# Expert-routing intermediates moved into a PSUM bank, with matching rescheduling of Pool and TensorE work in the FFN loop

A Trainium2 kernel in raw Bass, reviewed for correctness before it was run.

## The reference

~~~python
import numpy as np
import jax
import jax.numpy as jnp
def _softmax(x, axis=-1):
    return jax.nn.softmax(x, axis=axis)
def _gelu(x):
    return jax.nn.gelu(x, approximate=True)
def _silu(x):
    return jax.nn.silu(x)
def _sigmoid(x):
    return jax.nn.sigmoid(x)
def _layernorm(x, axis=-1, eps=1e-05):
    m = jnp.mean(x, axis=axis, keepdims=True)
    v = jnp.var(x, axis=axis, keepdims=True)
    return (x - m) / jnp.sqrt(v + eps)
def _scatter_add(tgt, idx, src, axis=0):
    return tgt.at[idx].add(src)
def _segment_sum(src, seg, n):
    return jax.ops.segment_sum(src, seg, n)
kernel_name = 'mk_seq_preln_d1_jaxref_r8_2adf8d'
def setup_inputs(seed: int=0):
    np.random.seed(seed)
    _w = jnp.asarray
    def _L0_attn_setup():
        import jax, jax.numpy as jnp
        import numpy as np
        B, S, E, H, W = (4, 256, 128, 16, 128)
        HD = E // H
        key = jax.random.key(seed)
        ks = jax.random.split(key, 5)
        scale = 1.0 / np.sqrt(E)
        x = jax.random.normal(ks[0], (B, S, E), dtype=jnp.float32)
        w_in = jax.random.uniform(ks[1], (3 * E, E), dtype=jnp.float32, minval=-scale, maxval=scale)
        b_in = jnp.zeros((3 * E,), dtype=jnp.float32)
        w_out = jax.random.uniform(ks[2], (E, E), dtype=jnp.float32, minval=-scale, maxval=scale)
        b_out = jnp.zeros((E,), dtype=jnp.float32)
        return {'x': x, 'w_in': w_in, 'b_in': b_in, 'w_out': w_out, 'b_out': b_out}
    _L0_attn_in = _L0_attn_setup()
    def _L0_ffn_setup():
        import jax, jax.numpy as jnp
        import numpy as np
        HIDDEN = 128
        INTER = 64
        N_EXPERTS = 16
        N_GROUP = 4
        TOPK_GROUP = 2
        TOP_K = 4
        SCALING = 2.5
        def _gate(x_flat, gate_w, e_bias):
            logits = x_flat @ gate_w.T
            scores = jax.nn.sigmoid(logits)
            scores_for_choice = scores + e_bias[None, :]
            T = x_flat.shape[0]
            per_group = N_EXPERTS // N_GROUP
            grouped = scores_for_choice.reshape(T, N_GROUP, per_group)
            top2, _ = jax.lax.top_k(grouped, 2)
            group_scores = top2.sum(-1)
            _, group_idx = jax.lax.top_k(group_scores, TOPK_GROUP)
            group_mask = jax.nn.one_hot(group_idx, N_GROUP, dtype=jnp.float32).sum(1) > 0
            score_mask = jnp.repeat(group_mask, per_group, axis=-1)
            tmp_scores = jnp.where(score_mask, scores_for_choice, 0.0)
            _, topk_idx = jax.lax.top_k(tmp_scores, TOP_K)
            topk_weight = jnp.take_along_axis(scores, topk_idx, axis=1)
            topk_weight = topk_weight / (topk_weight.sum(-1, keepdims=True) + 1e-20)
            topk_weight = topk_weight * SCALING
            return (topk_idx, topk_weight)
        key = jax.random.key(seed)
        ks = jax.random.split(key, 8)
        B, S = (2, 256)
        hidden_states = jax.random.normal(ks[0], (B, S, HIDDEN), dtype=jnp.float32)
        gate_w = jax.random.normal(ks[1], (N_EXPERTS, HIDDEN), dtype=jnp.float32) * 0.02
        e_bias = jnp.zeros((N_EXPERTS,), dtype=jnp.float32)
        gate_proj = jax.random.normal(ks[2], (N_EXPERTS, INTER, HIDDEN), dtype=jnp.float32) * 0.02
        up_proj = jax.random.normal(ks[3], (N_EXPERTS, INTER, HIDDEN), dtype=jnp.float32) * 0.02
        down_proj = jax.random.normal(ks[4], (N_EXPERTS, HIDDEN, INTER), dtype=jnp.float32) * 0.02
        shared_gate_w = jax.random.normal(ks[5], (INTER, HIDDEN), dtype=jnp.float32) * 0.02
        shared_up_w = jax.random.normal(ks[6], (INTER, HIDDEN), dtype=jnp.float32) * 0.02
        shared_down_w = jax.random.normal(ks[7], (HIDDEN, INTER), dtype=jnp.float32) * 0.02
        return {'hidden_states': hidden_states, 'gate_w': gate_w, 'e_bias': e_bias, 'gate_proj': gate_proj, 'up_proj': up_proj, 'down_proj': down_proj, 'shared_gate_w': shared_gate_w, 'shared_up_w': shared_up_w, 'shared_down_w': shared_down_w}
    _L0_ffn_in = _L0_ffn_setup()
    _d = {'L0_attn_x': _L0_attn_in['x'], 'L0_attn_w_in': _L0_attn_in['w_in'], 'L0_attn_b_in': _L0_attn_in['b_in'], 'L0_attn_w_out': _L0_attn_in['w_out'], 'L0_attn_b_out': _L0_attn_in['b_out'], 'L0_ffn_gate_w': _L0_ffn_in['gate_w'], 'L0_ffn_e_bias': _L0_ffn_in['e_bias'], 'L0_ffn_gate_proj': _L0_ffn_in['gate_proj'], 'L0_ffn_up_proj': _L0_ffn_in['up_proj'], 'L0_ffn_down_proj': _L0_ffn_in['down_proj'], 'L0_ffn_shared_gate_w': _L0_ffn_in['shared_gate_w'], 'L0_ffn_shared_up_w': _L0_ffn_in['shared_up_w'], 'L0_ffn_shared_down_w': _L0_ffn_in['shared_down_w']}
    _x0 = _d['L0_attn_x']
    _d['L0_attn_x'] = jax.random.normal(jax.random.fold_in(jax.random.key(seed), 1), (32, 256, 128), dtype=_x0.dtype)
    del _x0
    return _d
def reference(L0_attn_x, L0_attn_w_in, L0_attn_b_in, L0_attn_w_out, L0_attn_b_out, L0_ffn_gate_w, L0_ffn_e_bias, L0_ffn_gate_proj, L0_ffn_up_proj, L0_ffn_down_proj, L0_ffn_shared_gate_w, L0_ffn_shared_up_w, L0_ffn_shared_down_w):
    def _L0_attn_ref(x, w_in, b_in, w_out, b_out):
        import jax, jax.numpy as jnp
        import numpy as np
        B, S, E, H, W = (4, 256, 128, 16, 128)
        HD = E // H
        b, s, e = x.shape
        qkv = x @ w_in.T + b_in
        q, k, v = jnp.split(qkv, 3, axis=-1)
        q = q.reshape(b, s, H, HD).transpose(0, 2, 1, 3)
        k = k.reshape(b, s, H, HD).transpose(0, 2, 1, 3)
        v = v.reshape(b, s, H, HD).transpose(0, 2, 1, 3)
        scores = jnp.einsum('bhqd,bhkd->bhqk', q, k) / jnp.sqrt(jnp.asarray(HD, x.dtype))
        i = jnp.arange(s)[:, None]
        j = jnp.arange(s)[None, :]
        allowed = (j <= i) & (j >= i - W)
        scores = jnp.where(allowed[None, None], scores, jnp.asarray(-1000000000.0, x.dtype))
        attn = jax.nn.softmax(scores, axis=-1)
        out = jnp.einsum('bhqk,bhkd->bhqd', attn, v)
        out = out.transpose(0, 2, 1, 3).reshape(b, s, e)
        return out @ w_out.T + b_out
    def _L0_ffn_ref(hidden_states, gate_w, e_bias, gate_proj, up_proj, down_proj, shared_gate_w, shared_up_w, shared_down_w):
        import jax, jax.numpy as jnp
        import numpy as np
        HIDDEN = 128
        INTER = 64
        N_EXPERTS = 16
        N_GROUP = 4
        TOPK_GROUP = 2
        TOP_K = 4
        SCALING = 2.5
        def _gate(x_flat, gate_w, e_bias):
            logits = x_flat @ gate_w.T
            scores = jax.nn.sigmoid(logits)
            scores_for_choice = scores + e_bias[None, :]
            T = x_flat.shape[0]
            per_group = N_EXPERTS // N_GROUP
            grouped = scores_for_choice.reshape(T, N_GROUP, per_group)
            top2, _ = jax.lax.top_k(grouped, 2)
            group_scores = top2.sum(-1)
            _, group_idx = jax.lax.top_k(group_scores, TOPK_GROUP)
            group_mask = jax.nn.one_hot(group_idx, N_GROUP, dtype=jnp.float32).sum(1) > 0
            score_mask = jnp.repeat(group_mask, per_group, axis=-1)
            tmp_scores = jnp.where(score_mask, scores_for_choice, 0.0)
            _, topk_idx = jax.lax.top_k(tmp_scores, TOP_K)
            topk_weight = jnp.take_along_axis(scores, topk_idx, axis=1)
            topk_weight = topk_weight / (topk_weight.sum(-1, keepdims=True) + 1e-20)
            topk_weight = topk_weight * SCALING
            return (topk_idx, topk_weight)
        B, S, H = hidden_states.shape
        x = hidden_states.reshape(-1, H)
        T = x.shape[0]
        topk_idx, topk_weight = _gate(x, gate_w, e_bias)
        g = jnp.einsum('th,eih->eti', x, gate_proj)
        u = jnp.einsum('th,eih->eti', x, up_proj)
        inter = jax.nn.silu(g) * u
        expert_out = jnp.einsum('eti,ehi->eth', inter, down_proj)
        sel = expert_out[topk_idx, jnp.arange(T)[:, None]]
        y = jnp.einsum('tkh,tk->th', sel, topk_weight)
        y = y.reshape(B, S, H)
        sg = hidden_states @ shared_gate_w.T
        su = hidden_states @ shared_up_w.T
        shared_out = jax.nn.silu(sg) * su @ shared_down_w.T
        return y + shared_out
    x = L0_attn_x
    x = x + _L0_attn_ref(_layernorm(x, axis=-1), L0_attn_w_in, L0_attn_b_in, L0_attn_w_out, L0_attn_b_out)
    x = x + _L0_ffn_ref(_layernorm(x, axis=-1), L0_ffn_gate_w, L0_ffn_e_bias, L0_ffn_gate_proj, L0_ffn_up_proj, L0_ffn_down_proj, L0_ffn_shared_gate_w, L0_ffn_shared_up_w, L0_ffn_shared_down_w)
    return x
_drawn_inputs = setup_inputs
def setup_inputs(seed=0):
    import zlib
    import numpy as np
    out = dict(_drawn_inputs(seed))
    spreads = {'L0_attn_b_in': (0.0, 0.1), 'L0_attn_b_out': (0.0, 0.1), 'L0_ffn_e_bias': (0.0, 0.8)}
    factors = {'L0_ffn_gate_w': 8.0,
     'L0_ffn_gate_proj': 8.0,
     'L0_ffn_up_proj': 8.0,
     'L0_ffn_down_proj': 8.0,
     'L0_ffn_shared_gate_w': 8.0,
     'L0_ffn_shared_up_w': 8.0,
     'L0_ffn_shared_down_w': 8.0}
    for name, (base, spread) in spreads.items():
        noise = np.random.default_rng([zlib.crc32(name.encode()), seed]).standard_normal(out[name].shape)
        drawn = base * np.exp(spread * noise) if base else spread * noise
        out[name] = jnp.asarray(drawn.astype(out[name].dtype))
    for name, factor in factors.items():
        out[name] = (out[name] * factor).astype(out[name].dtype)
    return out
~~~

## The kernel before

This version passed the check below.

Parts that the change does not touch are left out, as marked.

~~~python
import math
import concourse.bass as bass
from concourse import mybir
from contextlib import ExitStack
FP32 = mybir.dt.float32
F32R = mybir.dt.float32r
BF16 = mybir.dt.bfloat16
FP16 = mybir.dt.float16
ALU = mybir.AluOpType
ACT = mybir.ActivationFunctionType
AX = mybir.AxisListType
EPS = 1e-5
MASKED = -1e30
MAX_UNIT = 1024.0
def build_block(nc, x, w_in, b_in, w_out, b_out, gate_w, e_bias, gate_proj, up_proj, down_proj,
                sh_gate, sh_up, sh_down, out):
    P = 128
    B, S, E = x.shape
    H, HD = 16, 8
    NE, I = gate_proj.shape[0], gate_proj.shape[1]
    TOK = 2 * S
    NT = TOK // P
    STEPS = B * S // TOK
    G, C = 4, 4
    KB = 32
    NB = S // KB
    WIN = 160
    SCALE = float(HD) ** -0.5
    TB = 64
    NKB = S // TB
    PAIRS = H // 2
    UNITS = 2 * (C + 1)
    PARTS = [slice(0, 4, 2), slice(0, 4, 3), slice(1, 3, 1)]
    QCOLS = [min(3 * TB, S - TB * m) for m in range(NKB)]
    KEY_BANKS = [[4, 5, 6, 0], [7, 3, 2, 1]]
    PADDED = 2
    KEYWIN = {}
    BANK_COLS = []
    for bank, blocks in enumerate(KEY_BANKS):
        at = 0
        for n in blocks:
            width = min(WIN, KB * (n + 1))
            KEYWIN[n] = (bank, at, KB * (n + 1) - width, width)
            at += width + (KB if n == PADDED else 0)
        BANK_COLS.append(at)
    CHUNKS = [n // KB for n in BANK_COLS]
    ENDS = (KEYWIN[3][1] + KEYWIN[3][3] - 2 * KB, 3 * KB)
    NCH = sum(CHUNKS)
    x_t = x.rearrange("b s e -> (b s) e").rearrange("(i t p) e -> i p t e", p=P, t=NT)
    out_t = out.rearrange("b s e -> (b s) e").rearrange("(i t p) e -> i p t e", p=P, t=NT)
    x1_d = nc.dram_tensor("x1_scratch", [STEPS, P, NT * E], FP32).ap()
    hl_d = nc.dram_tensor("qk_scratch", [2, 4, P, TOK], FP16).ap()
    wt_d = nc.dram_tensor("weight_scratch", [2, NE, TOK], FP32).ap()
    mx_d = nc.dram_tensor("max_scratch", [2, P, KB], FP16).ap()
    ctx = ExitStack()
    with ctx:
        def sb(name, shape, dt):
            return ctx.enter_context(nc.sbuf_tensor(name, shape, dt))
        def pb(name, shape, dt):
            return ctx.enter_context(nc.psum_tensor(name, shape, dt))
        def sem(name):
            return ctx.enter_context(nc.semaphore(name))
# ... lines 63 to 85 left out
        xhat = sb("xhat", [P, NT, E], FP32)
        xres = [sb(f"xres{p}", [P, NT, E], FP32) for p in range(2)]
        xT = sb("xT", [P, TOK], FP32)
        hl = sb("hl", [P, 2, 2, TOK], FP16)
        qdiag = sb("qdiag", [P, 2 * NB, C, KB], FP16)
        stacks = [sb(f"stacks{p}", [P, NE // 2 * TOK], FP32) for p in range(2)]
        qkstack = [t[:, 0:2 * G * TOK // 2].bitcast(FP16).rearrange("p (n g t) -> p n g t", n=2, g=G) for t in stacks]
        vdiag = [t[:, 2 * G * TOK // 2:NE // 2 * TOK].rearrange("p (n k) -> p n k", k=32) for t in stacks]
        spread = [t[:, :].rearrange("p (n t) -> p n t", t=TOK) for t in stacks]
        chunkmax = sb("chunkmax", [P, G, NCH], FP32)
        rowmax = sb("rowmax", [P, G, NB], FP32)
        rowmax16 = sb("rowmax16", [P, G * NB], FP16)
        rowmaxT = [sb(f"rowmaxT{b}", [P, KB], FP16) for b in range(2)]
        probs = [sb(f"probs{n}", [P, 512], FP32) for n in range(PAIRS)]
        tails = [sb(f"tails{n}", [P, 4 * TB], FP32) for n in range(2)]
        attT = sb("attT", [P, 2 * S], FP32)
        rden = sb("rden", [P, 2 * G * C], FP32)
        att = sb("att", [P, 2, P], FP32)
        attTn = sb("attTn", [P, 2 * P], FP32)
        x1 = [sb(f"x1_{p}", [P, NT, E], FP32) for p in range(2)]
        NP = NE // 2
        TOPK, SCALING = 4, 2.5
        CUT = -1.0
        DVE_OPS = 24
        UNIT = (1.0 + math.exp(-CUT)) / 2.0
        FILLER, TAKEN = -3e38, 3e38
        wgu_raw = sb("wgu_raw", [P, 2 * NP, E], FP32)
        wsh_raw = sb("wsh_raw", [P, E], FP32)
        wr_raw = sb("wr_raw", [NE, E], FP32)
        wd_raw = sb("wd_raw", [P, NE, I], FP32)
        wds_raw = sb("wds_raw", [P, I], FP32)
        bias = sb("bias", [P, NE], FP32)
        whigh = sb("whigh", [P, 2 * NP + 1, P], F32R)
        wlow = sb("wlow", [P, 2 * NP + 1, P], F32R)
        wrt = sb("wrt", [P, 2, NE], F32R)
        WHOLE = (5, 7)
        SPLIT = [p for p in range(NP) if p not in WHOLE]
        wd_high = sb("wd_high", [P, NP, E], F32R)
        wd_low = sb("wd_low", [P, NP, E], F32R)
        wd = sb("wd", [P, max(1, len(WHOLE)), E], FP32)
        product_high = [sb(f"product_high{n}", [P, TOK], F32R) for n in range(3)]
        product_low = [sb(f"product_low{n}", [P, TOK], F32R) for n in range(3)]
        wds = sb("wds", [I, E], FP32)
        xh = [sb(f"xh{p}", [P, TOK], F32R) for p in range(3)]
        xl = [sb(f"xl{p}", [P, TOK], F32R) for p in range(3)]
        logit = sb("logit", [P, NT, NE], FP32)
        below = sb("below", [P, NT, NE], FP32)
        over = sb("over", [P, NT, NE], FP32)
        inverse = sb("inverse", [P, NT, NE], FP32)
        tanh_over = sb("tanh_over", [P, NT, NE], FP32)
        choice_copy = sb("choice_copy", [P, NT, NE], FP32)
        pair_sums = sb("pair_sums", [P, NT * 4, 6], FP32)
        group = sb("group", [P, NT, 4], FP32)
        later = sb("later", [P, 4, 4], FP32)
        at_least = sb("at_least", [P, NT, 4, 4], FP32)
        beats = sb("beats", [P, NT, 4, 4], FP32)
        wins = sb("wins", [P, NT, 4], FP32)
        masked0 = sb("masked0", [P, NT, NE + 8 - TOPK], FP32)
        needles = sb("needles", [P, NT, 8], FP32)
        replaced = sb("replaced", [P, NT, NE + 8 - TOPK], FP32)
        picked = sb("picked", [P, NT, NE], FP32)
        chosen = sb("chosen", [P, NT, NE], FP32)
        total = sb("total", [P, NT], FP32)
        total1 = sb("total1", [P, NT], FP32)
        share = sb("share", [P, NT], FP32)
        weight = sb("weight", [P, NE, NT], FP32)
        weightQ = [sb(f"weightQ{p}", [P, NE * NT], FP32) for p in range(2)]
        silu = [probs[n][:, :] for n in (0, 1)]
        weighted = [probs[n][:, :] for n in (2, 3)]
        inter = [probs[n][:, :] for n in (4, 5, 6)]
        assert (NP + 1) % 3 == 0
        yT = probs[7][:, :]
        result = [sb(f"result{p}", [P, NT, E], FP32) for p in range(2)]
        ps_max2 = pb("ps_max", [P, 2, 512], FP32)
        ps_max = [ps_max2[:, n, :] for n in range(2)]
        ps_sc2 = pb("ps_sc", [P, 2, 512], FP32)
        ps_sc = [ps_sc2[:, n, :] for n in range(2)]
        ps_att = pb("ps_att", [P, 512], FP32)
        ps_a = pb("ps_a", [P, 512], FP32)
        ps_b = pb("ps_b", [P, 512], FP32)
        ps_c = pb("ps_c", [P, 512], FP32)
        product = ps_b[:, :]
        ROUTE = NT * 2 * NE
        score = ps_a[:, 0:NT * NE].rearrange("p (t n) -> p t n", t=NT)
        choice = ps_a[:, NT * NE:2 * NT * NE].rearrange("p (t n) -> p t n", t=NT)
        silu_below = ps_a[:, ROUTE:ROUTE + NT * NE].rearrange("p (t n) -> p t n", t=NT)
        masked = ps_a[:, ROUTE + NT * NE:ROUTE + 2 * NT * NE].rearrange("p (t n) -> p t n", t=NT)
        exceeds = ps_a[:, ROUTE + 2 * NT * NE:ROUTE + 3 * NT * NE].rearrange("p (t g e) -> p t g e", t=NT, g=4)
        reaches = ps_a[:, ROUTE + 3 * NT * NE:ROUTE + 4 * NT * NE].rearrange("p (t g e) -> p t g e", t=NT, g=4)
        rival = ps_a[:, ROUTE + 4 * NT * NE:ROUTE + 4 * NT * NE + NT * 4].rearrange("p (t g) -> p t g", t=NT)
        w_loaded = sem("w_loaded")
        brow_done = sem("brow_done")
        brow_ready = sem("brow_ready")
        bqk_done = sem("bqk_done")
        bqk_ready = sem("bqk_ready")
        b_loaded = sem("b_loaded")
        bo_loaded = sem("bo_loaded")
        const_ready = sem("const_ready")
        ident_ready = sem("ident_ready")
        rows_ready = sem("rows_ready")
        consts_ready = sem("consts_ready")
        ffn_consts_ready = sem("ffn_consts_ready")
        cleared = sem("cleared")
        stacks_copied = sem("stacks_copied")
        rstd_ready = sem("rstd_ready")
        wt_done = sem("wt_done")
        wt_ready = sem("wt_ready")
        bv_ready = sem("bv_ready")
        cvec_done = sem("cvec_done")
        cvec_ready = sem("cvec_ready")
        buffers_ready = [sem(f"buffers_ready{p}") for p in range(2)]
        x_loaded = [sem(f"x_loaded{p}") for p in range(2)]
        pool_chain = sem("pool_chain")
        dve_chain = sem("dve_chain")
        stats_ready = sem("stats_ready")
        dve_passed = sem("dve_passed")
        sp_passed = sem("sp_passed")
        xhat_ready = sem("xhat_ready")
        xres_ready = sem("xres_ready")
        xtr_done = sem("xtr_done")
        xT_ready = sem("xT_ready")
        qk_done = sem("qk_done")
        high_ready = sem("high_ready")
        low_ready = sem("low_ready")
        qdiag_ready = sem("qdiag_ready")
        v_done = sem("v_done")
        vdiag_ready = sem("vdiag_ready")
        split_stored = [sem(f"split_stored{p}") for p in range(2)]
        consts2_ready = sem("consts2_ready")
        qk_loaded = [sem(f"qk_loaded{p}") for p in range(2)]
        max_full = sem("max_full")
        max_free = sem("max_free")
        rowmax_ready = sem("rowmax_ready")
        max_stored = [sem(f"max_stored{b}") for b in range(2)]
        max_loaded = [sem(f"max_loaded{b}") for b in range(2)]
# ... lines 221 to 252 left out
        silu_ready = sem("silu_ready")
        gated_ready = sem("gated_ready")
        down_done = sem("down_done")
        weighted_ready = sem("weighted_ready")
# ... lines 257 to 263 left out
        WEIGHT_BANKS = [(("router",), NE), (("sh",), P)] + [(("gu", n), 4 * P) for n in range(0, 2 * NP, 4)]
        WEIGHT_BANKS.insert(4, (("x", 1), TOK))
        WEIGHT_BANKS.append((("x", 2), TOK))
        BANK_OF_X = {1: 4, 2: len(WEIGHT_BANKS) - 1}
        WEIGHT_BANKS += [(("down", n), 4 * P) for n in range(0, NP, 4)]
        N_SPLIT = len(WEIGHT_BANKS)
# ... lines 270 to 292 left out
        FIRST_MAXIMA = (1, 3, 5)
        def max_banks(d, u):
            return ps_sc2 if d == 0 and u in FIRST_MAXIMA else ps_max2
        def after(engine, semaphore, value):
            if value > 0:
# ... lines 298 to 300 left out
        BODIES = range(-1, STEPS + 2)
# ... lines 302 to 439 left out
        def _(pool):
# ... lines 441 to 516 left out
                    pool.wait_ge(const_ready, made())
                    select(edges2[rows, 1, :], ALU.is_ge, 0, [[-1, TB]], MASKED, 1).then_inc(const_ready, 1)
                    pool.wait_ge(const_ready, made())
                pool.sem_inc(consts2_ready, 1)
            def ffn_constants():
                nc.gpsimd.memset(masked0[:, :, :], FILLER).then_inc(const_ready, 1)
                pool.wait_ge(const_ready, made())
                nc.gpsimd.memset(needles[:, :, :], FILLER).then_inc(const_ready, 1)
                pool.wait_ge(const_ready, made())
                nc.gpsimd.memset(later[:, :, :], 1.0).then_inc(const_ready, 1)
                pool.wait_ge(const_ready, made())
                select(later[:, :, :], ALU.is_ge, -1, [[-1, 4], [1, 4]], 0.0, 0).then_inc(const_ready, 1)
                pool.wait_ge(const_ready, made())
                pool.sem_inc(ffn_consts_ready, 1)
            for i in range(STEPS):
                residual(i)
                if i == 0:
                    other_constants()
                layer_norm(i + 1)
                if i == 0:
                    ffn_constants()
            layer_norm(STEPS + 1)
            layer_norm(STEPS + 2)
            def scale_weight(d):
                if not valid(d):
                    return
                pool.wait_ge(share_ready, d + 1)
                after(pool, weightQ_ready, d)
                nc.gpsimd.tensor_tensor(weight[:, :, :].rearrange("p n t -> p t n"), chosen[:, :, :],
                                        share[:, :].unsqueeze(2).to_broadcast([P, NT, NE]), ALU.mult
                                        ).then_inc(weight_ready, 1)
            def weigh(d, p):
                n = (NP + 1) * d + p
                if p % (NP // 2) == 0:
                    pool.wait_ge(spread_loaded[d % 2][p // (NP // 2)], 32 * (d // 2 + 1))
                pool.wait_ge(silu_ready, n + 1)
                after(pool, gated_ready, n - 1 if p >= 2 else n - 2)
                nc.gpsimd.tensor_tensor(weighted[p % 2], silu[n % 2], spread[d % 2][:, p, :], ALU.mult
                                        ).then_inc(weighted_ready, 1)
            scale_weight(0)
            scale_weight(1)
            for d in range(STEPS):
                more = d + 3 < STEPS
                for p in range(NP):
                    weigh(d, p)
                    if p == 1 and more:
                        inverse_deviation(STEPS + d + 3)
                    if p == 2 and more:
                        centre(STEPS + d + 3)
                    if p == 3 and more:
                        normalise(STEPS + d + 3)
                scale_weight(d + 2)
        @block.scalar
        def _(act):
            def transpose_out(d):
                if not valid(d):
                    return
                act.wait_ge(xtr_done, d + 1)
                after(act, qk_done, 2 * d)
                after(act, v_done, 4 * d)
                nc.scalar.copy(xT[:, :], ps_a[:, :]).then_inc(xT_ready, 1)
            def high_part(d, n):
                if not valid(d):
                    return
                after(act, split_stored[1 - d % 2], 32 * ((d + 1) // 2))
                if n == 1:
                    after(act, max_full, 8 * d)
                act.wait_ge(qk_done, 2 * d + n + 1)
                act.wait_ge(bqk_ready, 1)
                nc.scalar.activation(hl[:, 0, n, :], (ps_b, ps_c)[n][:, :], ACT.Identity, bias=bqk[:, n:n + 1]
                                     ).then_inc(high_ready, 1)
            def spread_v(d):
                if not valid(d):
                    return
                act.wait_ge(buffers_ready[d % 2], 1)
                act.wait_ge(v_done, 4 * d + 4)
                after(act, pv_done, 6 * (d - 1))
                src = ps_a[:, :].rearrange("p (t n e d) -> p t n e d", t=NT, n=PAIRS, e=2)
                for a in range(2):
                    for e in range(2):
                        dst = vdiag[d % 2][TB * e:TB * e + TB, :, 16 * e:16 * e + HD]
                        dst = dst.rearrange("p (t a n) d -> p t a n d", a=2, n=PAIRS)
                        last = nc.scalar.copy(dst[:, :, a], src[TB * a:TB * a + TB, :, :, e, :])
                last.then_inc(vdiag_ready, 1)
            def exps(d, u):
                if not valid(d):
                    return
                b, r = u // (C + 1), u % (C + 1)
                after(act, pv_done, 6 * d + 3 * b + (r // 2 - 2 if r < C else 0))
                for s in range(2):
                    act.wait_ge(sc_full, 2 * UNITS * d + 2 * u + s + 1)
                    dst = probs[2 * r + s] if r < C else tails[s]
                    nc.scalar.activation(dst[:, :], ps_sc[s][:, 0:dst.shape[1]], ACT.Exp, scale=SCALE
                                         ).then_inc(probs_ready, 1)
            def take_att(d, b):
                if not valid(d):
                    return
# ... lines 614 to 668 left out
            def high_x(d):
# ... lines 670 to 672 left out
                if d >= 3:
                    act.wait_ge(g_done, (NP + 1) * (d - 2))
                nc.scalar.copy(xh[d % 3][:, :], (ps_att if d >= 3 else ps_a)[:, :]).then_inc(xh_ready, 1)
            def scores_of_experts(d):
                if not valid(d):
# ... lines 678 to 682 left out
            def silus(d, p):
                n = (NP + 1) * d + p
                act.wait_ge(g_done, n + 1)
                before = n - 2
                if before >= 0 and before % (NP + 1) < NP:
                    act.wait_ge(weighted_ready, NP * (before // (NP + 1)) + before % (NP + 1) + 1)
                elif before >= 0:
                    act.wait_ge(gated_ready, before + 1)
                rows = slice(0, P) if p < NP else slice(0, I)
                nc.scalar.activation(silu[n % 2][rows, :], ps_max[n % 2][rows, :], ACT.Silu).then_inc(silu_ready, 1)
            def high_product(d, p):
                if p not in SPLIT:
                    return
                n = (NP + 1) * d + p
                act.wait_ge(gated_ready, n + 1)
                after(act, down_done, n - 2)
                nc.scalar.copy(product_high[p % 3][:, :], product).then_inc(product_high_ready, 1)
# ... lines 700 to 736 left out
            for d in range(STEPS):
                if d > 0:
                    high_x(d + 2)
                for p in range(NP + 1):
                    silus(d, p)
                    if p > 0:
                        high_product(d, p - 1)
                    if p == 2 and d > 0:
                        take_y(d - 1)
                    if p == 3:
# ... lines 747 to 749 left out
        def _(dve):
# ... lines 751 to 879 left out
            def low_x(d):
                if not valid(d):
                    return
                dve.wait_ge(xh_ready, max(1, d - 1))
                tt(xl[d % 3][:, :], (ps_att if d >= 3 else ps_a)[:, :], xh[d % 3][:, :].bitcast(FP32), ALU.subtract
                   ).then_inc(xl_ready, 1)
            def sum_logits(d):
                dve.wait_ge(logit_done, d + 1)
                nc.vector.tensor_reduce(logit[:, :, :],
                                        ps_a[:, 0:NT * 2 * NE].rearrange("p (t a n) -> p t n a", t=NT, a=2),
                                        AX.X, ALU.add).then_inc(route_dve, 1)
            def clip(d):
                dve.wait_ge(route_dve, DVE_OPS * d + 1)
                nc.vector.tensor_scalar(below[:, :, :], logit[:, :, :], CUT, None, ALU.min).then_inc(route_dve, 1)
                nc.vector.tensor_scalar(over[:, :, :], logit[:, :, :], CUT, None, ALU.max).then_inc(clipped_ready, 1)
            def invert(d):
                dve.wait_ge(route_dve, DVE_OPS * d + 2)
# ... lines 897 to 967 left out
            def shares(d):
                dve.wait_ge(route_dve, DVE_OPS * d + 22)
                nc.vector.tensor_reduce(total[:, :], chosen[:, :, :], AX.X, ALU.add).then_inc(route_dve, 1)
                dve.wait_ge(route_dve, DVE_OPS * d + 23)
                nc.vector.tensor_scalar(total1[:, :], total[:, :], 1e-20 / UNIT, 1.0 / SCALING, ALU.add, ALU.mult
                                        ).then_inc(route_dve, 1)
                dve.wait_ge(route_dve, DVE_OPS * d + 24)
# ... lines 975 to 982 left out
            def gate(d, p):
# ... lines 984 to 989 left out
                else:
                    after(dve, down_done, n - 2)
                    dst = inter[p % 3]
                tt(dst, weighted[p % 2], ps_sc[n % 2][:, :], ALU.mult).then_inc(gated_ready, 1)
            def low_product(d, p):
                if p not in SPLIT:
# ... lines 996 to 998 left out
            def gate_shared(d):
# ... lines 1000 to 1002 left out
                tt(inter[NP % 3][0:I, :], silu[n % 2][0:I, :], ps_max[n % 2][I:2 * I, :], ALU.mult
                   ).then_inc(gated_ready, 1)
            def add_y(d):
                p = d % 2
# ... lines 1007 to 1069 left out
            for d in range(STEPS):
                route, more = d + 2 < STEPS, d + 3 < STEPS
                if d > 0:
                    low_x(d + 2)
                gate(d, 0)
                if more:
                    tile_statistics(STEPS + d + 3, 0)
                low_product(d, 0)
                gate(d, 1)
                transpose_weights(d + 1)
                if more:
                    tile_statistics(STEPS + d + 3, 1)
                low_product(d, 1)
                if more:
                    join_statistics(STEPS + d + 3)
                gate(d, 2)
# ... lines 1086 to 1125 left out
        def _(pe):
            mm = nc.tensor.matmul
            def transpose_x(d):
# ... lines 1129 to 1132 left out
                for t in range(NT):
                    last = nc.tensor.transpose(ps_a[:, t * P:(t + 1) * P], xhat[:, t, :], ident[:, :])
                last.then_inc(xtr_done, 1)
            def project_qk(d, n):
# ... lines 1137 to 1146 left out
            def project_v(d, t):
                if not valid(d):
                    return
                pe.wait_ge(xT_ready, d + 1)
                mm(ps_a[:, t * P:(t + 1) * P], xT[:, t * P:(t + 1) * P], wT[:, 2, :], start=True, stop=True
                   ).then_inc(v_done, 1)
            def masks(ps, h, windows, rows, pos):
                L = repeat[rows, :]
                for at, width, n, first, last_ in windows:
                    if n == 3 and not first:
                        dst = ps[h][:, at:at + n * width].rearrange("p (n w) -> p n w", n=n)[:, :, KB:2 * KB]
                        src = edges[rows, 1, :].unsqueeze(1).to_broadcast([32, n, KB])
                    elif first and last_:
                        dst = ps[h][:, at:at + n * width].rearrange("p (n w) -> p n w", n=n)
                        dst = dst.rearrange("p n (a k) -> p n a k", k=KB)[:, :, 0:width // KB:4, :]
# ... lines 1162 to 1169 left out
            def score_maxima(d, u):
# ... lines 1171 to 1182 left out
                for k, n in enumerate(KEY_BANKS[h]):
                    _, at, key0, width = KEYWIN[n]
                    span = width + (KB if n == PADDED else 0)
                    for m in range(2):
                        g = 2 * pair + m
                        rows = slice(32 * g, 32 * g + 32)
                        mm(banks[:, m, at:at + span], qdiag[rows, b * NB + n, :, :].rearrange("p c k -> p (c k)"),
                           hl[rows, 0, 1, b * S + key0:b * S + key0 + span],
                           start=(k == 0), stop=False, skip_group_check=True, tile_position=(32 * g, 0))
                    if width == WIN and windows and windows[-1][3]:
                        windows[-1][2] += 1
                    else:
                        windows.append([at, width, 1, width == WIN and n >= 4, True])
                if h == 1:
                    windows = windows[:1] + [[ENDS[0], ENDS[1], 3, False, True]]
# ... lines 1198 to 1202 left out
            def mask2(s, cols, edge):
                rows = slice(TB * s, TB * s + TB)
                n = (cols.stop - cols.start) // TB
                return mm(ps_sc[s][:, cols].rearrange("p (n k) -> p n k", n=n),
                          repeat2[rows, :, :].rearrange("p e k -> p (e k)"),
                          edges2[rows, edge, :].unsqueeze(1).to_broadcast([TB, n, TB]),
                          start=False, stop=True, skip_group_check=True, tile_position=(TB * s, 0))
            def scores(d, u):
# ... lines 1211 to 1218 left out
                after(pe, probs_ready, 2 * UNITS * d + 2 * u)
                if d == 0 and u == 0:
                    pe.wait_ge(max_free, 6)
                pieces = [(j, m) for m in range(NKB - 1)] if j < C else [(jj, NKB - 1) for jj in range(C)]
                for at, (jj, m) in enumerate(pieces):
                    q0 = b * S + TB * m
                    for r in range(C):
                        s, e = r // 2, r % 2
                        rows = slice(32 * r, 32 * r + 32)
                        dst = ps_sc[s][TB * e:TB * e + TB, :].rearrange("p (n k) -> p n k", k=TB)
                        dst = dst[:, at::NKB - 1, :][:, 0:QCOLS[m] // TB, :] if j < C else dst[:, at:at + 1, :]
                        mm(dst, qkstack[p][rows, 1, jj, q0:q0 + TB],
# ... lines 1231 to 1240 left out
            def attend(d, b, half):
# ... lines 1242 to 1244 left out
                pe.wait_ge(probs_ready, 2 * UNITS * d + 2 * (b * (C + 1) + 2 * half + 2))
                if b == 0 and half == 0:
                    pe.wait_ge(vdiag_ready, d + 1)
                if half == 0:
                    after(pe, attT_ready, 2 * d + b)
                for m in range(NKB - 1):
                    n = QCOLS[m] // TB
                    for x in range(4):
                        pair = 4 * half + x
                        last = mm(ps_att[32 * x:32 * x + 32, half * S + TB * m:half * S + TB * m + QCOLS[m]
                                         ].rearrange("p (n k) -> p n k", k=TB),
                                  vdiag[p][:, (b * NKB + m) * PAIRS + pair, :],
                                  probs[pair][:, :].rearrange("p (n k) -> p n k", k=TB)[:, m::NKB - 1, :][:, 0:n, :],
                                  start=(half == 0 and m == 0), stop=(m == NKB - 2), skip_group_check=True,
                                  tile_position=(0, 32 * x))
                last.then_inc(pv_done, 1)
# ... lines 1261 to 1361 left out
            def transpose_weight(n):
                what, bank = WEIGHT_BANKS[n][0], ps_max[n % 2]
                if n >= 2:
                    pe.wait_ge(fw_high, n - 1)
                    pe.wait_ge(fw_low, min(n - 1, N_SPLIT))
                if what[0] == "gu":
                    for t in range(4):
                        last = nc.tensor.transpose(bank[:, t * P:(t + 1) * P], wgu_raw[:, what[1] + t, :], ident[:, :])
                elif what[0] == "x":
                    pe.wait_ge(xhat_ready, STEPS + 1 + what[1])
                    for t in range(NT):
                        last = nc.tensor.transpose(bank[:, t * P:(t + 1) * P], xhat[:, t, :], ident[:, :])
                elif what[0] == "sh":
                    last = nc.tensor.transpose(bank[:, 0:P], wsh_raw[:, :], ident[:, :])
                elif what[0] == "router":
                    last = nc.tensor.transpose(bank[:, 0:NE], wr_raw[:, :], ident[0:NE, 0:NE])
                elif what[0] == "down":
                    for t in range(4):
                        n2 = 2 * (what[1] + t)
                        last = nc.tensor.transpose(bank[:, t * P:(t + 1) * P],
                                                   wd_raw[:, n2:n2 + 2, :].rearrange("p e i -> p (e i)"), ident[:, :])
                else:
                    last = nc.tensor.transpose(bank[0:I, 0:E], wds_raw[:, :], ident[:, :])
                last.then_inc(fw_done, 1)
            def transpose_x1(d):
                if not valid(d):
                    return
                pe.wait_ge(xhat_ready, STEPS + d + 1)
                if d == 0:
                    pe.wait_ge(vdiag_ready, STEPS)
                else:
                    pe.wait_ge(xl_ready, max(1, d - 2))
                    after(pe, result_ready, d - 3)
                bank = ps_a if d == 0 else ps_att
                for t in range(NT):
                    last = nc.tensor.transpose(bank[:, t * P:(t + 1) * P], xhat[:, t, :], ident[:, :])
                last.then_inc(xtr_done, 1)
            def route(d):
                if not valid(d):
                    return
                if d in BANK_OF_X:
                    pe.wait_ge(fw_low, BANK_OF_X[d] + 1)
                else:
                    pe.wait_ge(xl_ready, max(1, d - 1))
                after(pe, route_dve, DVE_OPS * (d - 1) + 22)
                for t in range(NT):
                    at = t * 2 * NE
                    cols = slice(t * P, (t + 1) * P)
                    mm(ps_a[:, at:at + 2 * NE], xh[d % 3][:, cols], wrt[:, :, :].rearrange("p a n -> p (a n)"),
                       start=(t == 0), stop=False, skip_group_check=True)
                    last = mm(ps_a[:, at:at + NE], xl[d % 3][:, cols], wrt[:, 0, :],
                              start=False, stop=True, skip_group_check=True)
                last.then_inc(logit_done, 1)
            def up(d, p):
                n = (NP + 1) * d + p
                after(pe, silu_ready, n - 1)
                after(pe, gated_ready, n - 1)
                if p == 0 and d >= 3:
                    pe.wait_ge(xl_ready, d - 1)
                slot = n % 2
                for q, bank in ((p, ps_max), (NP + p, ps_sc)) if p < NP else ((2 * NP, ps_max),):
                    mm(bank[slot][:, :], whigh[:, q, :], xh[d % 3][:, :], start=True, stop=False)
                    mm(bank[slot][:, :], whigh[:, q, :], xl[d % 3][:, :], start=False, stop=False)
                    last = mm(bank[slot][:, :], wlow[:, q, :], xh[d % 3][:, :], start=False, stop=True)
                    last.then_inc(g_done if bank is ps_max else u_done, 1)
            def down(d, p):
                if p == 0:
                    after(pe, yT_ready, d)
                if p < NP:
                    if p in SPLIT:
                        pe.wait_ge(product_low_ready, len(SPLIT) * d + SPLIT.index(p) + 1)
                        mm(ps_c[:, :], wd_high[:, p, :], product_high[p % 3][:, :], start=(p == 0), stop=False)
                        mm(ps_c[:, :], wd_high[:, p, :], product_low[p % 3][:, :], start=False, stop=False)
                        last = mm(ps_c[:, :], wd_low[:, p, :], product_high[p % 3][:, :], start=False, stop=False)
                    else:
                        pe.wait_ge(gated_ready, (NP + 1) * d + p + 1)
                        last = mm(ps_c[:, :], wd[:, WHOLE.index(p), :], inter[p % 3], start=(p == 0), stop=False)
                else:
                    pe.wait_ge(gated_ready, (NP + 1) * (d + 1))
                    last = mm(ps_c[:, :], wds[:, :], inter[p % 3][0:I, :], start=False, stop=True)
                last.then_inc(down_done, 1)
            def transpose_y(d):
                pe.wait_ge(yT_ready, d + 1)
                pe.wait_ge(xl_ready, min(d + 2, STEPS - 2))
                for t in range(NT):
                    last = nc.tensor.transpose(ps_att[:, t * P:(t + 1) * P], yT[:, t * P:(t + 1) * P], ident[:, :])
                last.then_inc(y_tr_done, 1)
            def last(now):
                scores(now, 0)
                transpose_att(now - 1, 1)
                score_maxima(now, 7)
                scores(now, 1)
                transpose_attn(now - 1, 1)
                project_att(now - 1, 1)
                scores(now, 2)
                pe.wait_ge(ffn_loaded, 16 * 8)
                pe.wait_ge(max_free, 8 * STEPS)
                transpose_x1(0)
                transpose_weight(0)
                transpose_weight(1)
                scores(now, 3)
                attend(now, 0, 0)
                scores(now, 4)
                pe.wait_ge(fw_low, 1)
                route(0)
                transpose_weight(2)
                scores(now, 5)
                attend(now, 0, 1)
                attend_tails(now, 0)
                transpose_weight(3)
                scores(now, 6)
                transpose_att(now, 0)
                transpose_weight(4)
                scores(now, 7)
                transpose_attn(now, 0)
                transpose_weight(5)
                attend(now, 1, 0)
                scores(now, 8)
                project_att(now, 0)
                transpose_weight(6)
                scores(now, 9)
                transpose_weight(7)
                attend(now, 1, 1)
                attend_tails(now, 1)
                transpose_weight(8)
                transpose_weight(9)
                route(1)
                transpose_att(now, 1)
                transpose_attn(now, 1)
                project_att(now, 1)
                transpose_weight(10)
            body(0)
            pe.wait_ge(consts2_ready, 1)
            for i in range(1, STEPS):
                body(i)
            last(STEPS - 1)
            pe.wait_ge(x1_ready, 2 * STEPS)
            pe.wait_ge(probs_ready, 2 * UNITS * STEPS)
            pe.wait_ge(fw_high, len(WEIGHT_BANKS))
            pe.wait_ge(fw_low, N_SPLIT)
            for d in range(STEPS):
                for p in range(NP + 1):
                    up(d, p)
                    n = (NP + 1) * d + p - 3
                    if n >= 0:
                        down(n // (NP + 1), n % (NP + 1))
                    if p == 1:
                        route(d + 2)
                    if p == 4 and d > 0:
                        transpose_y(d - 1)
                    if p == 7:
                        transpose_x1(d + 3)
            for p in range(NP - 2, NP + 1):
                down(STEPS - 1, p)
            transpose_y(STEPS - 1)
_INS = ["L0_attn_x", "L0_attn_w_in", "L0_attn_b_in", "L0_attn_w_out", "L0_attn_b_out",
        "L0_ffn_gate_w", "L0_ffn_e_bias", "L0_ffn_gate_proj", "L0_ffn_up_proj", "L0_ffn_down_proj",
        "L0_ffn_shared_gate_w", "L0_ffn_shared_up_w", "L0_ffn_shared_down_w"]
def kernel(**inputs):
    import numpy as _np
    import concourse.bacc as _bacc
    from concourse import mybir as _mybir
    from concourse.bass_utils import run_bass_kernel_spmd as _run
    nc = _bacc.Bacc("TRN2", target_bir_lowering=False, num_devices=1)
    arrays, args = {}, []
    for name in _INS:
        a = _np.ascontiguousarray(inputs[name])
        arrays[f"in_{name}_dram"] = a
        args.append(nc.dram_tensor(f"in_{name}_dram", a.shape, _mybir.dt.from_np(a.dtype), kind="ExternalInput").ap())
    shape = inputs["L0_attn_x"].shape
    args.append(nc.dram_tensor("out_dram", shape, _mybir.dt.float32, kind="ExternalOutput").ap())
    build_block(nc, *args)
    r = _run(nc, [arrays], core_ids=[0])
    return r.results[0]["out_dram"]
~~~

## The change

The change keeps two more small routing intermediates, `logit` and `total`, in unused columns of the `ps_a` bank instead of SBUF. On Pool it spreads the layer-norm steps over more expert pairs and defers `scale_weight`, so that `weigh` is not held up at the end of a step. On TensorE, `up` waits for the gate only before it refills `ps_sc`, except at `p == 1`, so the gate-projection matmuls can start earlier. `transpose_x1` moves one slot later to match the later `normalise`.

~~~diff
--- before.py
+++ after.py
@@ -127,9 +127,8 @@
         product_low = [sb(f"product_low{n}", [P, TOK], F32R) for n in range(3)]
         wds = sb("wds", [I, E], FP32)
         xh = [sb(f"xh{p}", [P, TOK], F32R) for p in range(3)]
         xl = [sb(f"xl{p}", [P, TOK], F32R) for p in range(3)]
-        logit = sb("logit", [P, NT, NE], FP32)
         below = sb("below", [P, NT, NE], FP32)
         over = sb("over", [P, NT, NE], FP32)
         inverse = sb("inverse", [P, NT, NE], FP32)
         tanh_over = sb("tanh_over", [P, NT, NE], FP32)
@@ -144,9 +143,8 @@
         needles = sb("needles", [P, NT, 8], FP32)
         replaced = sb("replaced", [P, NT, NE + 8 - TOPK], FP32)
         picked = sb("picked", [P, NT, NE], FP32)
         chosen = sb("chosen", [P, NT, NE], FP32)
-        total = sb("total", [P, NT], FP32)
         total1 = sb("total1", [P, NT], FP32)
         share = sb("share", [P, NT], FP32)
         weight = sb("weight", [P, NE, NT], FP32)
         weightQ = [sb(f"weightQ{p}", [P, NE * NT], FP32) for p in range(2)]
@@ -171,8 +169,11 @@
         silu_below = ps_a[:, ROUTE:ROUTE + NT * NE].rearrange("p (t n) -> p t n", t=NT)
         masked = ps_a[:, ROUTE + NT * NE:ROUTE + 2 * NT * NE].rearrange("p (t n) -> p t n", t=NT)
         exceeds = ps_a[:, ROUTE + 2 * NT * NE:ROUTE + 3 * NT * NE].rearrange("p (t g e) -> p t g e", t=NT, g=4)
         reaches = ps_a[:, ROUTE + 3 * NT * NE:ROUTE + 4 * NT * NE].rearrange("p (t g e) -> p t g e", t=NT, g=4)
+        SPARE = ROUTE + 4 * NT * NE + NT * 4
+        logit = ps_a[:, SPARE:SPARE + NT * NE].rearrange("p (t n) -> p t n", t=NT)
+        total = ps_a[:, SPARE + NT * NE:SPARE + NT * NE + NT]
         rival = ps_a[:, ROUTE + 4 * NT * NE:ROUTE + 4 * NT * NE + NT * 4].rearrange("p (t g) -> p t g", t=NT)
         w_loaded = sem("w_loaded")
         brow_done = sem("brow_done")
         brow_ready = sem("brow_ready")
@@ -558,15 +559,16 @@
             for d in range(STEPS):
                 more = d + 3 < STEPS
                 for p in range(NP):
                     weigh(d, p)
-                    if p == 1 and more:
+                    if p == 0 and d > 0:
+                        scale_weight(d + 1)
+                    if p == 2 and more:
                         inverse_deviation(STEPS + d + 3)
-                    if p == 2 and more:
+                    if p == 4 and more:
                         centre(STEPS + d + 3)
-                    if p == 3 and more:
+                    if p == 7 and more:
                         normalise(STEPS + d + 3)
-                scale_weight(d + 2)
         @block.scalar
         def _(act):
             def transpose_out(d):
                 if not valid(d):
@@ -1414,13 +1416,16 @@
                 last.then_inc(logit_done, 1)
             def up(d, p):
                 n = (NP + 1) * d + p
                 after(pe, silu_ready, n - 1)
-                after(pe, gated_ready, n - 1)
+                if p == 1:
+                    after(pe, gated_ready, n - 1)
                 if p == 0 and d >= 3:
                     pe.wait_ge(xl_ready, d - 1)
                 slot = n % 2
                 for q, bank in ((p, ps_max), (NP + p, ps_sc)) if p < NP else ((2 * NP, ps_max),):
+                    if bank is ps_sc:
+                        after(pe, gated_ready, n - 1)
                     mm(bank[slot][:, :], whigh[:, q, :], xh[d % 3][:, :], start=True, stop=False)
                     mm(bank[slot][:, :], whigh[:, q, :], xl[d % 3][:, :], start=False, stop=False)
                     last = mm(bank[slot][:, :], wlow[:, q, :], xh[d % 3][:, :], start=False, stop=True)
                     last.then_inc(g_done if bank is ps_max else u_done, 1)
@@ -1508,9 +1513,9 @@
                     if p == 1:
                         route(d + 2)
                     if p == 4 and d > 0:
                         transpose_y(d - 1)
-                    if p == 7:
+                    if p == NP:
                         transpose_x1(d + 3)
             for p in range(NP - 2, NP + 1):
                 down(STEPS - 1, p)
             transpose_y(STEPS - 1)
~~~

## The check

The check is the build for the chip, then a run in the instruction-level simulator with its race detector on. The run must end, and the outputs must be finite and agree with the reference within bounds. The ways it can end:

A. it passes
B. a data race: two accesses to the same memory (SBUF, PSUM or DRAM) that nothing orders, a PSUM bank conflict among them
C. a semaphore race: a wait that different increments can meet, or an increment or clear that is not ordered with a wait and can change what the wait sees
D. deadlock or hang: instructions wait on each other for ever, whether the build finds the cycle, the simulator stops, or the run times out
E. NaN or inf turns up in an output or on the way
F. wrong values: finite, but they differ from the reference by more than the check allows
G. a read of memory that was never written or still holds another tile's data, or an access out of bounds
H. the build refuses the kernel: no space, an operand or instruction that the hardware rules do not allow, or a check of the builder such as low-precision accumulation
I. the chip stops the program with an error

## The review, before the run

**PSUM bank `ps_a` (highest risk).** With NT=4 and NE=16, `ROUTE`=128 and `rival` ends at column 400. So `logit` is 400:464 and `total` is 464:468. This fits in 512 columns and overlaps no other view.

The bank is shared with TensorE: `route(d)` writes columns 0:128 with `start=(t == 0)`. Its guard against the previous step's routing is `after(pe, route_dve, DVE_OPS * (d - 1) + 22)`. Operation 22 was a sufficient limit while `total` was in SBUF.

Now `shares(d)` waits for operation 22 and then writes `total` into `ps_a` as operation 23. Operation 24 reads `total` back from `ps_a`. The value 22 therefore releases TensorE and the new VectorE write together. The Trainium skill's PSUM page says a TensorE write and a VectorE access to one bank and quadrant collide even at disjoint columns. The guard should be 24.

Whether another wait supplies the order depends on the step:
- **d ≥ 3:** `pe.wait_ge(xl_ready, max(1, d - 1))` needs `low_x(d)`. That runs at the head of VectorE trip d-2, after `shares(d-1)` in trip d-3. This is ordered.
- **route(1):** `transpose_weight(9)` has already waited for `fw_low` ≥ 8. This is ordered if `shares(0)` precedes that split on VectorE, which is plausible but not shown.
- **route(2):** it runs in trip 0 after only `up(0,0)` and `up(0,1)`, whose `gated_ready` and `silu_ready` limits are not positive. It has `fw_low` ≥ 10, the earlier `x1_ready` ≥ 32 and `route_dve` ≥ 46. Routing 1 starts only after `route(1)`, late in `last`, and is a chain of 24 operations. Its operations 47 and 48 probably follow the final `fw_low` and `x1_ready` increments. If so, nothing orders them against `route(2)`. This place deserves the least trust.

**`logit` in PSUM.** `sum_logits` reads 0:128 and writes 400:464 after `logit_done`. `clip` has one PSUM input. ScalarE writes `silu_below` in the same bank. That is safe if it waits for `clipped_ready`, which the second clip increments. If it starts at `route_dve` operation 2, it meets the `over` read. The wait is not shown.

**`up` waits.** `ps_max[n % 2]` was last read by `silus(n-2)`, covered by `silu_ready` ≥ n-1. The exception is `gate_shared`, which reads `ps_max` rows I:2I; its slot is refilled at p=1, and `if p == 1` keeps that wait. `ps_sc` is refilled after `gated_ready` ≥ n-1. At p=NP only `ps_max` is written, and its previous user was pair 6, read by ScalarE. Safe.

**`scale_weight`.** The old calls covered steps 0, 1 and 2..17; the new ones cover 0, 1 and 2..16, and 16 is invalid with STEPS=16. So `weight_ready` still counts 16. `share_ready` for d+1 comes from VectorE trip d-1. `transpose_weights(d+1)` sits after `gate(d,1)`, while Pool scales after `weigh(d,0)`, so there is no cycle. It also precedes routing d+2, which rewrites `chosen` and `share`.

**Layer norm and `transpose_x1`.** `normalise` follows `weigh(d,7)`, which needs `gate(d,5)` and `silus(d,7)`. TensorE has issued `up(d,8)` and `down(d,5)` before it waits for `xhat`, so both can finish. `high_x(d+3)` and `low_x(d+3)` are at the head of the next trip. No deadlock found. The bank is still guarded by `xl_ready` and `result_ready`.

**Shapes, dtypes, numerics.** All moved data is fp32 with the same view shapes and the same arithmetic. Every location is written by VectorE before it is read. `start=True` clears bits, not data. Safe.

Chances: A 0.38, B 0.53, C 0.01, D 0.03, E 0.01, F 0.02, G 0.01, H 0.01, I 0.00.

Forecast: B.

## The result

The version failed with a data race.

~~~text
PsumBankConflict: PSUM bank conflict (core 0): PE WRITE(ps_a) and the earlier DVE WRITE(ps_a) both use PSUM bank 5, partitions 0-31, and nothing orders them: the earlier instruction is DVE instruction #817 and engine PE is only synchronized with DVE instructions through #816. Two engines may not access one 2048-byte PSUM bank within the same 32-partition quadrant at the same time, reads included and whether or not their bytes overlap (here partitions 0-127 on DVE and 0-127 on PE): the bank is one single-ported RAM per partition and the hardware does not arbitrate. On trn2 the NEFF runs to completion and NRT reports TRAINIUM_NC_ERROR_TYPE_PSUM_COLLISION (NRT_EXEC_COMPLETED_WITH_ERR, code 1004), a colliding read can return corrupted data and a colliding Activation or DVE write is mostly dropped; measured for every pairing of a PE write, an Activation read or write and a DVE read or write in one block, clean across quadrants and across banks. Order the two with a semaphore wait, or put them on different banks. (neuron-cc's scheduler fences such pairs, in a pass concourse does not run; Tile serializes the accesses to each PSUM bank.)
Prior Instruction I-5301 : DVE TensorReduce wait:S[route_dve]>=46 out=[dt.float32@ps_a_set+464:[[512, 128], [1, 4]]] in=[dt.float32@chosen_set:[[64, 128], [16, 4], [1, 16]]] op=AluOpType.add axis=AxisListType.X  update:S[route_dve]++1
Current Instruction I-13788 :  PE Matmult wait:S[route_dve]>=46 out=[dt.float32@ps_a_set:[[512, 128], [1, 32]]] in=[dt.float32r@wrt_set:[[32, 128], [1, 32]], dt.float32r@xh2_set:[[512, 128], [1, 128]]] start_tensor_calc=True stop_tensor_calc=False tile_size=(128, 128) tile_position=(0, 0) 
~~~

## The repair

A later version passed the same check. Against the failing version:

~~~diff
--- before.py
+++ after.py
@@ -1399,19 +1399,19 @@
                     last = nc.tensor.transpose(bank[:, t * P:(t + 1) * P], xhat[:, t, :], ident[:, :])
                 last.then_inc(xtr_done, 1)
             def route(d):
                 if not valid(d):
                     return
                 if d in BANK_OF_X:
                     pe.wait_ge(fw_low, BANK_OF_X[d] + 1)
                 else:
                     pe.wait_ge(xl_ready, max(1, d - 1))
-                after(pe, route_dve, DVE_OPS * (d - 1) + 22)
+                after(pe, route_dve, DVE_OPS * (d - 1) + 24)
                 for t in range(NT):
                     at = t * 2 * NE
                     cols = slice(t * P, (t + 1) * P)
                     mm(ps_a[:, at:at + 2 * NE], xh[d % 3][:, cols], wrt[:, :, :].rearrange("p a n -> p (a n)"),
                        start=(t == 0), stop=False, skip_group_check=True)
                     last = mm(ps_a[:, at:at + NE], xl[d % 3][:, cols], wrt[:, 0, :],
                               start=False, stop=True, skip_group_check=True)
                 last.then_inc(logit_done, 1)
             def up(d, p):
~~~

## Why

The fault is one stale wait on the shared bank `ps_a`. Before the change, `total` was an SBUF tensor. The change made it a view of `ps_a`. With NT = 4 and NE = 16, `ROUTE` is 128 and `SPARE` is 128 + 256 + 16 = 400, so `logit` takes columns 400:464 and `total` takes 464:468. The tool prints the VectorE output as `ps_a_set+464:[[512, 128], [1, 4]]`, which is exactly `total`.

The guard that keeps the next routing off this bank was left as it stood:

`after(pe, route_dve, DVE_OPS * (d - 1) + 22)`

The routing steps on VectorE count up `route_dve`, 24 per step. In `shares(d)`, the reduction into `total` is preceded by `dve.wait_ge(route_dve, DVE_OPS * d + 22)`. It raises the count to 23. The `tensor_scalar` that reads `total` follows and raises it to 24. The limit of 22 was therefore set for a version in which those last two operations did not touch `ps_a`, and that version passed.

Both instructions in the message wait for 46. On VectorE, 24·1 + 22 = 46 is `shares(1)`. On TensorE, 24·(2 − 1) + 22 = 46 is `route(2)`. The operand `xh2_set` agrees, since 2 % 3 = 2. One increment releases both. VectorE then writes columns 464:468 while TensorE may write columns 0:32 of the same bank on all partitions. The tool says the same in instruction numbers: TensorE is synchronized with VectorE only through #816, and the write to `total` is #817.

No other wait fills the gap. `route(2)` runs in trip d = 0 at p == 1, after `up(0, 0)` and `up(0, 1)`. Their `gated_ready` limits are −1 and 0, so they wait for nothing there. Since 2 is in `BANK_OF_X`, `route(2)` waits on `fw_low` instead of `xl_ready`. The earlier waits on `fw_low`, `fw_high`, `x1_ready` and `probs_ready` do not reach #817, or the tool would not have stopped.

The repair is a single changed value, 22 to 24. `route(2)` now waits for 48, which is reached only when the `tensor_scalar` that reads `total` has completed. That orders both new accesses, the write and the read back, before the matmul. A limit of 23 would order the write but leave that read exposed to the same matmul (not run). The repair adds a real dependency and so cures the fault; it does not hide it from the check.

Everything else in the change stayed as it was and the repaired version passed. So `logit` in PSUM, the Pool rescheduling, the relaxed `up` waits and the later `transpose_x1` needed no repair to pass the check. The relaxed wait in `up` could not have mattered at this point, because the old line also waited for nothing at n = 0 and n = 1.

The report shows only the first conflict. It does not settle whether any later step was also unordered in the failing version. The repaired guard covers every step.

## On a chip

Yes, where the two overlap in time: the Trainium skill's PSUM page says a TensorE write and a VectorE access to one bank and 32-partition quadrant raise a collision error with status 1004, even at disjoint columns, and that a colliding VectorE write is mostly dropped. A dropped write would leave `total` wrong and with it the expert weights of that step. This rests on that page and on the tool message; no chip run is shown.

## The review in hindsight

The review was right, and its deciding step was to recount the old guard against the new location of `total`: "The value 22 therefore releases TensorE and the new VectorE write together." It then asked, step by step, whether a different wait supplied the order by accident. It singled out `route(2)` because that step follows only `up(0,0)` and `up(0,1)`, whose limits are not positive, and because routing 1 starts late in `last`, so that its last operations probably come after the other waits are met. The tool named exactly that pair, with both sides waiting for 46, and the review's proposed guard of 24 is the repair.

What it left open, whether the final `fw_low` and `x1_ready` waits cover operations 47 and 48, hung on VectorE lines that are left out. Its chances showed that. No real flaw decided anything.

## What to carry to other kernels

When an intermediate moves from SBUF into a PSUM bank that another engine also reads or writes, find every wait that guards the bank and count it again: the last access to the bank may now be the last read of the moved value, not the operation that was last before. Disjoint columns give no protection, because the conflict is per bank and quadrant. A count that was exact for the old layout may release the other engine on the very increment that releases the new access. Check the first few trips separately, since they may skip waits that order the later ones.
